# A change to a kernel

A Trainium2 kernel in raw Bass. Each change is traced through the code before it is run; then its result is given, and at the end why.

## The inputs

From the reference program:

~~~python
kernel_name = 'mk_adaln_attn_ffn_d1_seqx_r8_5a3939'
~~~

The reference program's inputs, by name, type and shape:

~~~text
x: float32 [32, 32, 512]
itok_B_0_30: int32 [32]
itok_B_0_7: int32 [32]
L0_cond_weights: float32 [32, 32, 32]
L0_attn_wq: float32 [512, 512]
L0_attn_wk: float32 [512, 512]
L0_attn_wv: float32 [512, 512]
L0_attn_wo: float32 [512, 512]
L0_cond2_W: float32 [512, 512]
L0_cond2_Wr: float32 [8, 512]
L0_cond2_A: float32 [8, 16, 512]
L0_cond2_B: float32 [8, 512, 16]
L0_ffn_up: float32 [16, 32, 128]
L0_ffn_down: float32 [16, 128, 32]
L0_ffn_perm: int32 [512]
~~~

## The kernel

This version passes the check below. Parts that the changes do not touch are left out, as marked.

~~~python
from contextlib import ExitStack
import numpy as np
import concourse.bass as bass
from concourse import mybir
F32 = mybir.dt.float32
F32R = mybir.dt.float32r
I32 = mybir.dt.int32
U32 = mybir.dt.uint32
BF16 = mybir.dt.bfloat16
ALU = mybir.AluOpType
ACT = mybir.ActivationFunctionType
AX_X = mybir.AxisListType.X
P = 128
B, T, D = 32, 32, 512
NH, HD = 32, 16
E, R = 8, 16
FH, FD, FM = 16, 32, 128
LANG_BIAS, SCALING = 5.0, 2.0
KC = D // P
# ... lines 20 to 22 left out
G = TILES // GT
N = GT * P
# ... lines 25 to 31 left out
for _name, _n in [("select", SC * T), ("pair", 2), ("pos", 1), ("expert", E), ("ident", P), ("cos", T), ("sin", T),
                  ("causal", T), ("head", HG), ("half", 2), ("pick", E), ("tie", E * E)]:
# ... lines 34 to 37 left out
def constants(weights):
    p = np.arange(P)
    c = np.zeros((P, CW), np.float32)
# ... lines 41 to 52 left out
    put("half", (p // (2 * T))[:, None] == np.arange(2)[None])
# ... lines 54 to 59 left out
def build(nc, x, xT, who, wq, wk, wv, wo, w2b, wr, wa, up, down, consts, cols, out):
    ctx = ExitStack()
    with ctx:
        def sb(name, shape, dt=F32):
            return ctx.enter_context(nc.sbuf_tensor(name, shape, dt))
        def sem(name):
            return ctx.enter_context(nc.semaphore(name))
# ... lines 67 to 86 left out
        xt = sb("xt", [P, 2, KC, N])
# ... lines 88 to 104 left out
        raw_w2b = [xt[:, r, :, :].rearrange("p c n -> p (c n)")[:, 0:WB] for r in range(2)] + [
# ... lines 106 to 129 left out
        hs = act_flat[:, 2 * N:3 * N]
# ... lines 131 to 148 left out
        zeros = rot[:, 0, 0:P]
# ... lines 150 to 153 left out
        BANKS = {"A": 2, "S": 2, "F": 4}
        rings = {r: [ctx.enter_context(nc.psum_tensor(f"ps_{r}{i}", [P, 512], F32)) for i in range(n)]
                 for r, n in BANKS.items()}
        full = {r: [sem(f"{r}{i}_full") for i in range(n)] for r, n in BANKS.items()}
        free = {r: [sem(f"{r}{i}_free") for i in range(n)] for r, n in BANKS.items()}
        def A(g, k):
            if g == 0:
                return "A", k if k < Q else k - V + 2
            return "A", 8 * g - 6 + k
        def S_at(g):
            return 8 * g if g else 2
        def cond_banks(g):
            if g == 1:
                return [("S", 2 + r) for r in range(2)]
            return [A(g, COND + r) for r in range(2)] + ([("S", r) for r in range(2)] if g == 0 else [])
        def QK(g, i):
            if g == 0:
                return Fi(("Q", "K")[i // 2], i % 2)
            return A(g, (Q, K_)[i // 2] + i % 2)
        def S_scores(g, i):
            if g == G - 1:
                return A(G, i) if i < 2 else ("S", S_at(g) + i - 2)
            if g == 0 and i < 2:
                return Fi("scores", i)
            return "S", S_at(g) + i
        def PVi(g, t):
            if g == G - 1:
                return A(G, 2 + t)
            return "S", S_at(g) + 4 + (2 if g else 1) * t
        def S_down(g, h):
            if g + 1 < G - 1:
                return "S", S_at(g + 1) + 5 + 2 * h
            return "S", S_at(G - 1) + 2 * (g - (G - 2)) + 2 + h
        F_AT = {}
        def f_fill(*names):
            for name in names:
                F_AT[name] = len(F_AT)
        f_fill(("sel",), ("Q", 0), ("Q", 1), ("K", 0), ("K", 1), ("scores", 0),
               ("scores", 1))
        f_fill(("w2", 0), ("w2", 1), ("w2", 2), ("b", 0), ("w2", 3))
        def f_ffn(g):
            f_fill((g, "LR"), (g, "LH"), (g, "W", 0), (g, "LT"))
            if g + 1 < G:
                f_fill((g, "W", 1))
            f_fill((g, "GTR"))
            f_fill(*((g, "UP", r, j) for r in range(2) for j in range(4)))
        for _g in range(G):
            if _g:
                f_ffn(_g - 1)
            if _g + 1 < G:
                f_fill((_g, "WO", 0), (_g, "WO", 1))
        f_ffn(G - 1)
        f_fill((G - 1, "UN", 1))
        def Fi(*name):
            return "F", F_AT[name]
        def Wi(g, i):
            return A(G, 6) if (g, i) == (G - 1, 1) else Fi(g, "W", i)
        def WOi(g, i):
            return A(G, 4 + i) if g == G - 1 else Fi(g, "WO", i)
        def UNi(i):
            return Fi(G - 1, "UN", 1) if i else A(G, 8)
        def Y_chunk(c):
            return A(G, 7) if c == KC - 1 else S_down(G - 1, c // 2)
        def wsel_of(g):
            return wsel[:, :, :, :].rearrange("p d r t -> p t r d")[:, GT * g:GT * g + GT, :, :]
        def vz_of(g, t):
            return vz[:, (GT * g + t) % 3, :, :, :]
        def half_at(s, r):
            return r if s == 0 else 1 - r
        def prep(name, k=0):
            return Fi(name, k)
        def wait_rope(eng, g, i):
            if (g, i) == (0, 3):
                eng.wait_ge(roped_v, 1)
            else:
                eng.wait_ge(roped, ropes_to(g, i))
        def wait_kbd(eng, g, t, c):
            s, n = kbd_at[g, t, c]
            eng.wait_ge(s, n)
        COND, Q, K_, V = 0, 2, 4, 6
        def bank(item):
            r, n = item
            return rings[r][n % BANKS[r]]
        def half_of(part, r, cs=slice(0, KC)):
            return xc[:, part, cs, :, P // 2 * r:P // 2 * r + P // 2]
        def by_half(item, chunks=KC):
            return bank(item)[:, 0:chunks * P].rearrange("p (c t n) -> p c t n", c=chunks, t=GT)
        def first_cond(h, r):
            return cond_banks(0)[2 * h + r]
        def wait_free(eng, item):
            r, n = item
            if n >= BANKS[r]:
                eng.wait_ge(free[r][n % BANKS[r]], n // BANKS[r])
        def wait_full(eng, item):
            r, n = item
            eng.wait_ge(full[r][n % BANKS[r]], n // BANKS[r] + 1)
        def wait_read(eng, item):
            r, n = item
            eng.wait_ge(free[r][n % BANKS[r]], n // BANKS[r] + 1)
# ... lines 253 to 258 left out
        def wait_scored(eng, n):
            tile, c = n // KC, n % KC
            if c == KC - 1:
                wait_full(eng, S_scores(tile // GT, 2 * (tile % GT) + 1))
            else:
                eng.wait_ge(scored, (KC - 1) * tile + c + 1)
        def wait_pv(eng, n):
            tile, c = n // 4, n % 4
            if c == 3:
                wait_full(eng, PVi(tile // GT, tile % GT))
            else:
                eng.wait_ge(pv_done, 3 * tile + c + 1)
        def s_full(item):
            return full[item[0]][item[1] % BANKS[item[0]]]
        def s_free(item):
            return free[item[0]][item[1] % BANKS[item[0]]]
        d_x = [sem(f"d_x{g}") for g in range(G)]
        d_cst, d_con, d_ids = sem("d_cst"), sem("d_con"), sem("d_ids")
        zero_ready = sem("zero_ready")
        d_w = {n: sem(f"d_{n}") for n in ("wq", "wk", "wv", "wo", "w2b", "a", "r")}
        d_wq1, d_wq2 = sem("d_wq1"), sem("d_wq2")
        d_xt = [sem(f"d_xt{g}") for g in range(G)]
        d_x1 = [sem(f"d_x1_{g}") for g in range(G)]
        d_up, d_dn = sem("d_up"), sem("d_dn")
        w_hi, w_lo, wo_lo = sem("w_hi"), sem("w_lo"), sem("wo_lo")
        d_out = [sem(f"d_out{g}") for g in range(G)]
        onehot_ready = sem("onehot_ready")
        setup = sem("setup")
        wbd_ready = sem("wbd_ready")
        prep_hi = sem("prep_hi")
# ... lines 289 to 294 stand in the diff
        kbd_v, kbd_p, kbd_a, scored = sem("kbd_v"), sem("kbd_p"), sem("kbd_a"), sem("scored")
        maxed, exped = sem("maxed"), sem("exped")
        mask_ready = sem("mask_ready")
        summed, recip, normed, turned = sem("summed"), sem("recip"), sem("normed"), sem("turned")
        pbd_a, pbd_v, pv_done = sem("pbd_a"), sem("pbd_v"), sem("pv_done")
        xc_again = sem("xc_again")
        o_hi = sem("o_hi")
        x1_hi, x1_low = sem("x1_hi"), sem("x1_low")
        gstep, gex_ready = sem("gstep"), sem("gex_ready")
        gap, gexp = sem("gap"), sem("gexp")
        hg_hi, hg_ready = sem("hg_hi"), sem("hg_ready")
        kbd_by = {"a": kbd_a, "p": kbd_p, "v": kbd_v}
        kbd_at, made = {}, {"a": 0, "p": 0, "v": 0}
        def blocks_by(g, engine, *tiles_chunks):
            for t, c in tiles_chunks:
                made[engine] += 1
                kbd_at[g, t, c] = kbd_by[engine], made[engine]
        blocks_by(0, "a", (0, 0), (0, 1), (1, 2))
        blocks_by(0, "v", (0, 2), (0, 3))
        blocks_by(0, "p", (1, 0), (1, 1), (1, 3))
        blocks_by(1, "a", (0, 0), (1, 0))
        blocks_by(1, "v", (0, 2), (1, 2))
        blocks_by(1, "p", (0, 1), (0, 3), (1, 1), (1, 3))
        for _g in range(2, G):
            blocks_by(_g, "v", (0, 0), (0, 2), (1, 0), (1, 2))
            blocks_by(_g, "p", (0, 1), (0, 3), (1, 1), (1, 3))
        x_d = x.rearrange("(g t b) c d -> g (b c) t d", g=G, t=GT)
        out_d = out.rearrange("(g c p) n -> g p c n", g=G, p=P)
        w_d = {"wq": wq, "wk": wk, "wv": wv, "wo": wo}
        block = ctx.enter_context(nc.Block())
        @block.sync
        def _(sp):
            def load_x(g):
                sp.dma_start(xs[:, g % XS, :, :], x_d[g]).then_inc(d_x[g], 16)
            def load_xt(g):
                sp.dma_start(xt[:, g % 2, :, :], xT[g]).then_inc(d_xt[g], 16)
            def load_w(name):
                sp.dma_start(raw[name], w_d[name].rearrange("(c p) k -> p c k", p=P)).then_inc(d_w[name], 16)
            sp.dma_start(cst[:, 0:EARLY], consts[:, 0:EARLY]).then_inc(d_cst, 16)
            load_x(0)
            wq_rows = wq.rearrange("(c p) k -> p c k", p=P)
            sp.dma_start(raw["wq"][:, 0:1, :], wq_rows[:, 0:1, :]).then_inc(d_w["wq"], 16)
            sp.dma_start(raw["wq"][:, 1:2, :], wq_rows[:, 1:2, :]).then_inc(d_wq1, 16)
            sp.dma_start(raw["wq"][:, 2:4, :], wq_rows[:, 2:4, :]).then_inc(d_wq2, 16)
            sp.dma_start(cst[:, EARLY:CW], consts[:, EARLY:CW]).then_inc(d_con, 16)
            load_w("wk")
            load_w("wv")
            load_x(1)
            wait_w(sp, "wk")
            load_w("wo")
            sp.dma_start(raw_a, wa.rearrange("(c p) k -> p c k", p=P)).then_inc(d_w["a"], 16)
            sp.dma_start(upw[:, :, :], up).then_inc(d_up, 16)
            sp.dma_start(dn[:, :, :], down).then_inc(d_dn, 16)
            sp.dma_start(rT[:, :, :], wr.rearrange("(c p) k -> p c k", p=P)).then_inc(d_w["r"], 16)
            for it in cond_banks(0):
                wait_full(sp, it)
            load_x(2)
            for it in cond_banks(1):
                wait_full(sp, it)
            load_x(3)
            wait_full(sp, prep("w2", KC - 1))
            load_xt(0)
            load_xt(1)
            for r in range(2):
                wait_full(sp, A(2, COND + r))
            sp.dma_start(col_no, cols).then_inc(d_cols, 16)
            for g in range(G - 1):
                for i in range(2):
                    wait_read(sp, WOi(g, i))
                sp.dma_start(out_d[g], xt[:, g % 2, :, :]).then_inc(d_x1[g], 16)
                if g + 2 < G:
                    sp.wait_ge(d_x1[g], 16)
# ... lines 367 to 378 stand in the diff
                for c in range(KC):
                    pool.indirect_dma_start(out=raw_w2b[c], out_offset=None, in_=w2b,
                                            in_offset=bass.IndirectOffsetOnAxis(
                                                ap=permc[:, c:c + 1].bitcast(U32), axis=0)
                                            ).then_inc(d_w["w2b"], 16)
            def rope(g, i):
                dst = (qr, kr)[i // 2][:, 2 * (i % 2):2 * (i % 2) + 2, :].rearrange("p c (b d) -> p (c b) d", d=T)
                rv = rot_of(g, i).rearrange("p c (b d) -> p (c b) d", d=T)
                pool.wait_ge(rot_shuf, ropes_to(g, i))
                pool.tensor_tensor(rv, rv, con("sin").unsqueeze(1).to_broadcast([P, 2 * N // T, T]),
                                   ALU.mult).then_inc(rot_sin, 1)
                pool.wait_ge(rot_sin, ropes_to(g, i))
                wait_read(pool, QK(g, i))
                pool.tensor_tensor(dst, dst, rv, ALU.add).then_inc(roped, 1)
            def k_blocks(g, t, c):
                n = 8 * g + 4 * t + c
                wait_rope(pool, g, 2 + c // 2)
                if g:
                    wait_scored(pool, n - GT * KC)
                kv = kr[:, c, P * t:P * t + P].rearrange("p (b s) -> p b s", b=BT)
                pool.tensor_tensor(
                    kbd[:, t, c, :, :].rearrange("p b (h s) -> p b h s", h=HG),
                    kv.unsqueeze(2).to_broadcast([P, BT, HG, T]),
                    con("head").unsqueeze(1).unsqueeze(3).to_broadcast([P, BT, HG, T]),
                    ALU.mult).then_inc(kbd_p, 1)
            def again(g):
                if g:
                    wait_read(pool, cond_banks(g)[0])
                else:
                    for h in range(2):
                        wait_read(pool, first_cond(h, 0))
                for part in range(2):
                    pool.tensor_copy(half_of(part, 2), half_of(part, 0)).then_inc(xc_again, 1)
            def wo_half(h):
                rows = slice(2 * h, 2 * h + 2)
# ... lines 414 to 416 left out
            def add_rows(g, *cs):
                if cs[0] == 0:
                    pool.wait_ge(rows_ready, G - 1)
                    pool.wait_ge(d_x1[g], 16)
                for c in cs:
                    wait_read(pool, S_down(g, c // 2))
                    pool.indirect_dma_start(out=out, out_offset=bass.IndirectOffsetOnAxis(
                                                ap=row_at[:, g, c:c + 1], axis=0),
                                            in_=y[:, c, :], in_offset=None, compute_op=ALU.add
                                            ).then_inc(d_out[g], 16)
# ... lines 427 to 472 left out
        def _(pe):
            def mm3(dst, hi_l, lo_l, hi_r, lo_r, start, stop, skip=False):
                pe.matmul(dst, hi_l, hi_r, start=start, stop=False, skip_group_check=skip)
                pe.matmul(dst, hi_l, lo_r, start=False, stop=False, skip_group_check=skip)
                return pe.matmul(dst, lo_l, hi_r, start=False, stop=stop, skip_group_check=skip)
            def prep_w2(k):
# ... lines 479 to 482 left out
                last.then_inc(s_full(it), 1)
            def prep_b():
# ... lines 485 to 488 left out
                last.then_inc(s_full(it), 1)
            def select():
                it = Fi("sel")
                for j in range(BT):
                    at = slice(T * j, T * j + T)
                    last = pe.matmul(bank(it)[at, 0:SC * T], onehot[:, at], wst[:, :],
                                     start=True, stop=True, skip_group_check=True)
                last.then_inc(s_full(it), 1)
            def first_conds():
                pe.wait_ge(d_x[0], 16)
                pe.wait_ge(wbd_ready, 1)
                for c in range(KC):
                    for t in range(GT):
                        for r in range(2):
                            it = first_cond(c // 2, r)
                            rows = slice(P // 2 * r, P // 2 * r + P // 2)
                            at = P * (c % 2) + P // 2 * t
                            last = pe.matmul(bank(it)[:, at:at + P // 2], xs[rows, 0, t, P * c:P * c + P],
                                             wbd[rows, t, :, :], start=True, stop=True, skip_group_check=True)
                            if t == GT - 1 and c % 2:
                                last.then_inc(s_full(it), 1)
            def cond(g, t):
# ... lines 511 to 516 left out
                for c in range(KC):
                    for r, it in enumerate(its):
                        rows = slice(P // 2 * r, P // 2 * r + P // 2)
                        at = P * c + P // 2 * t
                        last = pe.matmul(bank(it)[:, at:at + P // 2], xs[rows, g % XS, t, P * c:P * c + P],
                                         wbd[rows, t, :, :], start=True, stop=True, skip_group_check=True)
                        if t == GT - 1 and c == KC - 1:
                            last.then_inc(s_full(it), 1)
            def first_q():
# ... lines 526 to 529 left out
                for k in range(KC):
# ... lines 531 to 534 left out
                    for i, it in enumerate(its):
# ... lines 536 to 541 left out
                        if k == KC - 1:
                            last.then_inc(s_full(it), 1)
            def qk(g, name, i):
# ... lines 545 to 559 left out
                last.then_inc(s_full(it), 1)
            def v(g, t):
                it = A(g, V + t)
# ... lines 563 to 566 left out
                for k in range(KC):
                    if g == 0 and t == 0 and k % 2 == 0:
                        wait_w(pe, "wv", k // 2 + 1)
                    for r in range(2):
                        at, half = slice(P // 2 * r, P // 2 * r + P), slice(D // 2 * r, D // 2 * r + D // 2)
                        last = mm3(bank(it)[:, half], xc[:, 0, k, t, at], xc[:, 1, k, t, at],
                                   W[:, 0, k, half], W[:, 1, k, half], r == 0 and k == 0, r == 1 and k == KC - 1,
                                   skip=True)
                last.then_inc(s_full(it), 1)
            def scores(g, t):
# ... lines 577 to 581 left out
                for r, it in enumerate(its):
                    rows = slice(P // 2 * r, P // 2 * r + T)
                    pe.matmul(bank(it)[:, :], ident_b[rows, :, :],
                              mask_b[rows, :].unsqueeze(1).to_broadcast([T, NH // 2, T]),
                              start=True, stop=False, skip_group_check=True)
                wait_rope(pe, g, 3)
                for c in range(KC):
                    wait_kbd(pe, g, t, c)
                    for b in range(BT):
                        at = P * t + T * b
                        s, q = divmod(b, 2)
                        for r in range(2):
                            rows = slice(P // 2 * r, P // 2 * r + P // 2)
                            strip = T * (2 * half_at(s, r) + q)
                            last = pe.matmul(bank(its[s])[strip:strip + T, P * c:P * c + P],
                                             qr[rows, c, at:at + T], kbd[rows, t, c, b, :], start=False, stop=True,
                                             skip_group_check=True)
                        if c == KC - 1 and q:
                            last.then_inc(s_full(its[s]), 1)
                    if c < KC - 1:
                        last.then_inc(scored, 1)
            def pv(g, t, c):
                it = PVi(g, t)
                if c == 0:
                    wait_free(pe, it)
                    wait_read(pe, A(g, V + t))
# ... lines 608 to 613 left out
                for k in (2 * (c % 2), 2 * (c % 2) + 1):
                    at = P * k + P // 2 * s
                    for j in range(4):
                        last = pe.matmul(bank(it)[32 * j:32 * j + 32, at:at + P // 2],
                                         vz_of(g, t)[:, 4 * k + j, 2 * s:2 * s + 2, :],
                                         pbd_of(g, t, s)[:, 4 * k + j, :], start=True, stop=True,
                                         skip_group_check=True)
                last.then_inc(pv_done if c < KC - 1 else s_full(it), 1)
            def wo_proj(g, i):
# ... lines 623 to 633 left out
                last.then_inc(s_full(it), 1)
            def router(g):
                it = Fi(g, "LR")
# ... lines 637 to 639 left out
                for k in range(KC):
                    last = pe.matmul(bank(it)[T * k:T * k + T, 0:N], rT[:, k, :], xt[:, g % 2, k, :],
                                     start=True, stop=True, skip_group_check=True)
                last.then_inc(s_full(it), 1)
            def lora_down(g, i):
                it = Fi(g, "LH")
# ... lines 646 to 651 left out
                if i == 1:
                    last.then_inc(s_full(it), 1)
            def turn_logits(g):
                it = Fi(g, "LT")
                wait_free(pe, it)
                wait_read(pe, Fi(g, "LR"))
# ... lines 658 to 660 left out
                last.then_inc(s_full(it), 1)
            def turn_gates(g):
                it = Fi(g, "GTR")
# ... lines 664 to 668 left out
                last.then_inc(s_full(it), 1)
# ... lines 670 to 677 left out
            def experts_lora(g, i):
                it = Wi(g, i)
                pe.wait_ge(hg_ready, g + 1)
                for h in range(2):
                    c = 2 * i + h
                    last = mm3(bank(it)[:, N * h:N * h + N], bT[:, 0, P * c:P * c + P], bT[:, 1, P * c:P * c + P],
                               hg[:, 0, :], hg[:, 1, :], False, h == 1, skip=True)
                last.then_inc(s_full(it), 1)
            def ffn_up(g, r):
                wait_read(pe, Wi(g, r))
                for c in (2 * r, 2 * r + 1):
                    for j in range(4):
                        it = Fi(g, "UP", r, j)
                        if c % 2 == 0:
                            wait_free(pe, it)
                        at = slice(FD * j, FD * j + FD)
                        last = pe.matmul(bank(it)[:, N * (c % 2):N * (c % 2) + N], upw[at, c, :], x2[at, c, :],
                                         start=True, stop=True)
                        if c % 2:
                            last.then_inc(s_full(it), 1)
            def ffn_down(g, c):
                alone = g == G - 1 and c // 2 == 1
                it = Y_chunk(c) if alone else S_down(g, c // 2)
                at = 0 if alone else N * (c % 2)
                if at == 0:
                    wait_free(pe, it)
                for j in range(4):
                    if c % 2 == 0:
                        wait_read(pe, Fi(g, "UP", c // 2, j))
                for j in range(4):
                    last = pe.matmul(bank(it)[32 * j:32 * j + 32, at:at + N],
                                     dn[:, 4 * c + j, :], act[:, c // 2, j, c % 2, :],
# ... lines 710 to 736 stand in the diff
            v(0, 0)
            v(0, 1)
            cond(1, 0)
            cond(1, 1)
            pe.wait_ge(d_con, 16)
            pe.wait_ge(d_w["w2b"], 16 * KC)
            prep_w2(0)
            prep_w2(1)
            scores(0, 0)
            scores(0, 1)
            for g in range(G):
                more = g + 1 < G
                if g:
                    router(g - 1)
                    lora_down(g - 1, 0)
                    lora_down(g - 1, 1)
                    if more:
                        experts_base(g - 1, 0)
                        turn_logits(g - 1)
                    else:
                        turn_logits(g - 1)
                        experts_base(g - 1, 0)
                    experts_base(g - 1, 1)
                    experts_base(g - 1, 2)
                    if not more:
                        turn_gates(g - 1)
                    experts_base(g - 1, 3)
                if more:
                    qk(g + 1, "wq", 0)
# ... lines 766 to 821 left out
                    scores(g + 1, 0)
                wo_proj(g, 0)
                wo_proj(g, 1)
                if more:
                    scores(g + 1, 1)
                if g == 0:
                    wait_read(pe, prep("w2", KC - 1))
                    wait_read(pe, prep("b"))
                    wait_w(pe, "a", 1)
                    pe.wait_ge(d_w["r"], 16)
                    pe.wait_ge(d_up, 16)
                    pe.wait_ge(d_dn, 16)
            ffn_down(G - 2, 2)
            ffn_down(G - 2, 3)
            router(G - 1)
            lora_down(G - 1, 0)
            turn_logits(G - 1)
            lora_down(G - 1, 1)
            experts_base(G - 1, 0)
            experts_base(G - 1, 1, (0, 1))
            turn_gates(G - 1)
            experts_base(G - 1, 1, (2, 3))
            experts_base(G - 1, 2, (0,))
            experts_lora(G - 1, 0)
            experts_base(G - 1, 2, (1, 2, 3))
            ffn_up(G - 1, 0)
            experts_base(G - 1, 3)
            experts_lora(G - 1, 1)
            ffn_down(G - 1, 0)
            ffn_down(G - 1, 1)
            ffn_up(G - 1, 1)
            pe.wait_ge(unperm_ready, KC)
            pe.wait_ge(y_hi, 1)
            for i in range(2):
                unpermute(0, 0, i, first=True)
                unpermute(1, 0, i)
            wait_read(pe, S_down(G - 1, 0))
            for i in range(2):
                unpermute(0, 1, i)
# ... lines 861 to 875 stand in the diff
                return sc.activation(dst, src, ACT.Copy)
            def w_his(name, src, dst, landed, halves=(0, 1)):
                for h, got in enumerate(landed):
                    if h not in halves:
                        continue
                    if got is not None:
                        sc.wait_ge(got, 16)
                    rows = slice(KC // len(landed) * h, KC // len(landed) * h + KC // len(landed))
                    copy(dst[:, 0, rows, :], src[:, rows, :]).then_inc(w_hi, 1)
            def blocks(g):
                wait_read(sc, Fi("sel"))
                for it in cond_banks(g - 1):
                    wait_full(sc, it)
                for b in range(2):
                    i = sc.activation(wbd[:, :, b, :].rearrange("p t (r d) -> p t r d", r=BT), wsel_of(g), ACT.Copy,
                                      scale=con("pair")[:, b:b + 1])
                i.then_inc(wbd_ready, 1)
            def masks():
                sc.wait_ge(d_con, 16)
                copy(mask_b[:, :], con("causal")).then_inc(mask_ready, 1)
                for r in range(2):
                    rows = slice(P // 2 * r, P // 2 * r + T)
                    copy(ident_b[rows, :, :], con("ident")[rows, rows].unsqueeze(1).to_broadcast([T, BT, T])
                         ).then_inc(mask_ready, 1)
            def turned_hi(it, dst):
                wait_full(sc, it)
                copy(dst, bank(it)[:, :]).then_inc(prep_hi, 1)
            def cond_hi(g, r):
                it = cond_banks(g)[r]
                wait_full(sc, it)
# ... lines 906 to 915 left out
            def first_cond_hi(h, r):
                it = first_cond(h, r)
                wait_full(sc, it)
                sc.activation(half_of(0, r, slice(2 * h, 2 * h + 2)), by_half(it, 2), ACT.Copy).then_inc(xc_hi, 1)
            def v_out(g, t):
                it = A(g, V + t)
# ... lines 922 to 925 left out
                sc.activation(vz_of(g, t)[:, :, 0:4:3, :], heads, ACT.Copy, scale=con("half")[:, 0:1])
                for r in range(2):
                    last = sc.activation(vz_of(g, t)[:, :, 2 - r, :], heads[:, :, r, :], ACT.Copy,
                                         scale=con("half")[:, 1:2])
# ... lines 930 to 941 left out
            def h_out(g):
                it = Fi(g, "LH")
                wait_full(sc, it)
                copy(hs, bank(it)[:, 0:N]).then_inc(s_free(it), 1)
# ... lines 946 to 959 left out
            def gelu(g, r):
                for j in range(4):
                    it = Fi(g, "UP", r, j)
# ... lines 963 to 972 left out
            def y_out(g, i):
                it = S_down(g, i)
                wait_full(sc, it)
                if g:
                    sc.wait_ge(d_out[g - 1], 16 * KC)
                copy(y[:, 2 * i:2 * i + 2, :], bank(it)[:, :].rearrange("p (c n) -> p c n", n=N)
                     ).then_inc(s_free(it), 1)
            def y_his(i):
                wait_full(sc, WOi(G - 1, 1))
                split_hi(S_down(G - 1, i), y2[:, 0, 2 * i:2 * i + 2, :], y_hi)
            def y_hi_chunk(c):
                it = Y_chunk(c)
                wait_full(sc, it)
                copy(y2[:, 0, c, :], bank(it)[:, 0:N]).then_inc(y_hi, 1)
            def o_out(g, t):
                if g + 1 < G:
                    wait_full(sc, A(g + 1, V + t))
                split_hi(PVi(g, t), attn[:, 0, :, t, :], o_hi)
            def x1_out(g, i):
                wait_read(sc, WOi(g, i))
                copy(x1[:, 0, 2 * i:2 * i + 2, :], xt[:, g % 2, 2 * i:2 * i + 2, :]).then_inc(x1_hi, 1)
# ... lines 994 to 1062 left out
                    probs_block(g, 0, 1)
                    exp(g, 2)
                    exp(g, 3)
                    gelu_table(g - 1)
                    o_out(g, 0)
                    x2_out(g - 1, 0)
                    x2_out(g - 1, 1)
                    probs_block(g, 1, 0)
                    gelu(g - 1, 0)
                    o_out(g, 1)
                    gelu(g - 1, 1)
                    y_out(g - 1, 0)
                    exp_table()
                if more:
                    exp(g + 1, 0)
                    exp(g + 1, 1)
                x1_out(g, 0)
                if g + 2 < G:
                    wait_full(sc, WOi(g, 1))
                    cond_hi(g + 2, 0)
                x1_out(g, 1)
                if g + 2 < G:
                    cond_hi(g + 2, 1)
            y_out(G - 2, 1)
            gate_exp(G - 1)
            h_out(G - 1)
            gelu_table(G - 1)
            x2_out(G - 1, 0)
            gelu(G - 1, 0)
            y_his(0)
# ... lines 1093 to 1098 stand in the diff
            def step(ins):
                steps[0] += 1
                ins.then_inc(setup, 1)
                ve.wait_ge(setup, steps[0])
            def split_lo(it, hi, lo, s_hi, n_hi):
                ve.wait_ge(s_hi, n_hi)
                src = bank(it)[:, 0:hi.free_size()]
                if len(hi.shape) == 3:
                    src = src.rearrange("p (c n) -> p c n", n=hi.shape[-1])
                wait_full(ve, it)
                ve.tensor_tensor(lo, src, hi.bitcast(F32), ALU.subtract).then_inc(s_free(it), 1)
            def w_los(name, src, dst, n, halves=(0, 1)):
                for h in halves[:n]:
                    rows = slice(KC // n * h, KC // n * h + KC // n)
                    ve.wait_ge(w_hi, W_AT[name] + h + 1)
                    ve.tensor_tensor(dst[:, 1, rows, :], src[:, rows, :], dst[:, 0, rows, :].bitcast(F32),
                                     ALU.subtract).then_inc(w_lo, 1)
            def w2_los(*ks):
                for k in ks:
                    split_lo(prep("w2", k), WT["w2"][:, 0, k, :], WT["w2"][:, 1, k, :], prep_hi,
                             k + 1 if k < KC - 1 else KC + 1)
            def cond_lo(g, r):
                it = cond_banks(g)[r]
                ve.wait_ge(xc_hi, GT * g + r + 3)
                wait_full(ve, it)
                ve.tensor_tensor(half_of(1, r), by_half(it), half_of(0, r).bitcast(F32), ALU.subtract
                                 ).then_inc(s_free(it), 1)
            def first_cond_lo(h, r):
                it = first_cond(h, r)
                cs = slice(2 * h, 2 * h + 2)
                ve.wait_ge(xc_hi, 2 * h + r + 1)
                wait_full(ve, it)
                ve.tensor_tensor(half_of(1, r, cs), by_half(it, 2), half_of(0, r, cs).bitcast(F32), ALU.subtract
                                 ).then_inc(s_free(it), 1)
            def turn_selected():
                it = Fi("sel")
# ... lines 1135 to 1137 left out
            def blocks(g):
                wait_read(ve, Fi("sel"))
# ... lines 1140 to 1145 left out
            def rope(g, i):
# ... lines 1147 to 1155 left out
                half = HD // 2
                order = [(j + half) if j % HD < half else (j - half) for j in range(32)]
# ... lines 1158 to 1162 left out
                if (g, i) == (0, 3):
# ... lines 1164 to 1169 left out
                    ve.tensor_tensor(dst, dst, rv, ALU.add).then_inc(roped_v, 1)
# ... lines 1171 to 1190 left out
            def sums(g, i):
                n = 4 * g + i
                ve.wait_ge(exped, n + 1)
                ve.tensor_reduce(sm[:, i, :], pr[:, i, :, :], AX_X, ALU.add).then_inc(summed, 1)
# ... lines 1195 to 1210 left out
            def add_x(g, i):
                it = WOi(g, i)
                half = xt[:, g % 2, 2 * i:2 * i + 2, :]
                wait_full(ve, it)
                ve.wait_ge(d_xt[g], 16)
                ve.tensor_tensor(half, bank(it)[:, :].rearrange("p (c n) -> p c n", n=N), half, ALU.add
                                 ).then_inc(s_free(it), 1)
            def x1_lo(g, i):
                at = slice(2 * i, 2 * i + 2)
                ve.wait_ge(x1_hi, 2 * g + i + 1)
                ve.tensor_tensor(x1[:, 1, at, :], xt[:, g % 2, at, :], x1[:, 0, at, :].bitcast(F32), ALU.subtract
                                 ).then_inc(x1_low, 1)
            def unpermuter():
                wait_full(ve, A(G - 1, Q + 1))
                ve.wait_ge(d_cols, 16)
                for c in range(KC):
                    ve.tensor_scalar(unperm[:, c, :], col_no, permf[:, c:c + 1], None, ALU.is_equal
                                     ).then_inc(unperm_ready, 1)
            def y_lo_half():
                split_lo(S_down(G - 1, 0), y2[:, 0, 0:2, :], y2[:, 1, 0:2, :], y_hi, 1)
            def y_lo_chunk(c):
                it = Y_chunk(c)
                ve.wait_ge(y_hi, c)
                wait_full(ve, it)
                ve.tensor_tensor(y2[:, 1, c, :], bank(it)[:, 0:N],
                                 y2[:, 0, c, :].bitcast(F32), ALU.subtract).then_inc(y_low, 1)
            def x2_second():
                it = Wi(G - 1, 1)
                wait_full(ve, it)
                ve.tensor_copy(x2[:, 2:4, :], bank(it)[:, :].rearrange("p (c n) -> p c n", n=N)
                               ).then_inc(s_free(it), 1)
            def add_ffn(i):
                it = UNi(i)
                half = xt[:, (G - 1) % 2, 2 * i:2 * i + 2, :]
# ... lines 1245 to 1250 stand in the diff
                ve.tensor_copy(lg, bank(it)[:, 0:N]).then_inc(s_free(it), 1)
            gsteps = [0]
            def gate(ins):
                gsteps[0] += 1
                ins.then_inc(gstep, 1)
                ve.wait_ge(gstep, gsteps[0])
            def gates_top(g):
                it = Fi(g, "LT")
                wide = [P, GT, E]
                def w(v):
                    return v.unsqueeze(2).to_broadcast(wide)
                wait_full(ve, it)
                ve.tensor_tensor(L, bank(it)[:, 0:GT * E].rearrange("p (t e) -> p t e", t=GT),
                                 bias[:, GT * g:GT * g + GT, :], ALU.add).then_inc(s_free(it), 1)
                wait_read(ve, it)
                gate(ve.tensor_reduce(m1, L, AX_X, ALU.max))
                ve.tensor_tensor(odds, L, w(m1), ALU.subtract).then_inc(gap, 1)
                pairs = [P, GT, E, E]
                gate(ve.tensor_tensor(over, L.unsqueeze(2).to_broadcast(pairs), L.unsqueeze(3).to_broadcast(pairs),
                                      ALU.subtract))
                tie = con("tie").rearrange("p (e f) -> p e f", e=E).unsqueeze(1).to_broadcast(pairs)
                gate(ve.tensor_tensor(over, over, tie, ALU.is_ge))
                gate(ve.tensor_reduce(rank, over, AX_X, ALU.add))
            def gates_out(g):
                ve.wait_ge(gexp, g + 1)
                gate(ve.scalar_tensor_tensor(out=top, in0=rank, scalar=1.5, in1=odds, op0=ALU.is_lt, op1=ALU.mult))
                gate(ve.tensor_reduce(total, top, AX_X, ALU.add))
                gate(ve.reciprocal(inverse, total))
                for t in range(GT):
                    last = ve.tensor_scalar(gex[:, t, :, :], top[:, t, :].unsqueeze(2).to_broadcast([P, E, R]),
                                            inverse[:, t:t + 1], SCALING, ALU.mult, ALU.mult)
                last.then_inc(gex_ready, 1)
            def gate_h(g):
                it = Fi(g, "GTR")
                wait_full(ve, it)
                wait_read(ve, Fi(g, "LH"))
                ve.tensor_tensor(hgf, bank(it)[:, 0:N], hs, ALU.mult).then_inc(s_free(it), 1)
# ... lines 1288 to 1304 left out
            def rows_at():
                step(ve.tensor_copy(permf, permc[:, :]))
                for g in range(G - 1):
                    ve.tensor_scalar(row_at[:, g, :], permc[:, :], 1.0, float(D * g), ALU.mult, ALU.add
                                     ).then_inc(rows_ready, 1)
            ve.memset(zeros, 0.0).then_inc(zero_ready, 1)
# ... lines 1311 to 1399 left out
                    rows_at()
                    o_lo(0, 1)
                    split_lo(prep("b"), bT[:, 0, :], bT[:, 1, :], prep_hi, KC)
                    w2_los(3)
                if more:
                    max_shift(g + 1, 0)
                    max_shift(g + 1, 1)
                if g == 0:
                    w_los("a", raw_a, aT, 1)
                add_x(g, 0)
                if more:
                    sums(g + 1, 0)
                x1_lo(g, 0)
                if g + 2 == G:
                    sums(G - 1, 1)
                add_x(g, 1)
                if g + 2 < G:
                    cond_lo(g + 2, 0)
                if g + 2 == G:
                    turn(G - 1, 0)
                if g + 1 == G:
                    logits_out(g)
                x1_lo(g, 1)
                if g + 2 < G:
                    cond_lo(g + 2, 1)
            gates_top(G - 1)
            gates_out(G - 1)
            gate_h(G - 1)
            unpermuter()
            x2_second()
            y_lo_half()
# ... lines 1431 to 1437 stand in the diff
    a = {n: np.asarray(inputs[n]) for n in inputs}
    a["xT"] = a["x"].reshape(G, N, KC, P).transpose(0, 3, 2, 1)
    heads = np.array([(16 * r + 4 * c + h) * HD + d for c in range(KC) for r in range(2) for h in range(HG)
                      for d in range(HD)])
    seq_at = (BT * np.arange(TILES)[None] + (np.arange(P) // T)[:, None])
    of_row = np.broadcast_to(a["itok_B_0_30"].reshape(TILES, BT).T.reshape(1, B), (P, B))
    matrix_at = np.where(np.arange(P)[:, None] // T == np.arange(BT)[None], np.arange(P)[:, None] % T, -1).astype(np.int32)
    a["ids"] = np.concatenate([of_row, a["itok_B_0_7"][seq_at], a["L0_ffn_perm"].reshape(KC, P).T,
                               matrix_at], axis=1)
    a["L0_cond_weights"] = a["L0_cond_weights"].reshape(T, T, BT, SC).transpose(2, 0, 3, 1).reshape(P, SC * T)
    for n in ("L0_attn_wq", "L0_attn_wk"):
        a[n] = a[n][heads].T
    a["L0_attn_wv"] = a["L0_attn_wv"].T
    pairs = np.array([(16 * r + 4 * c + j) * HD + d for c in range(KC) for j in range(4) for r in range(2)
                      for d in range(HD)])
    a["L0_attn_wo"] = a["L0_attn_wo"].T[pairs]
    a["L0_cond2_Wr"] = np.pad(a["L0_cond2_Wr"].T, ((0, 0), (0, T - E)))
    a["L0_cond2_A"] = a["L0_cond2_A"].reshape(E * R, D).T
    a["w2b"] = np.concatenate([a["L0_cond2_W"], a["L0_cond2_B"].transpose(1, 0, 2).reshape(D, E * R)], axis=1)
    a["L0_ffn_up"] = a["L0_ffn_up"].reshape(KC, 4, FD, FM).transpose(1, 2, 0, 3).reshape(P, KC, FM)
    a["L0_ffn_down"] = a["L0_ffn_down"].transpose(1, 0, 2)
    return a
def kernel(**inputs):
    import concourse.bacc as _bacc
    from concourse.bass_utils import run_bass_kernel_spmd as _run
    nc = _bacc.Bacc("TRN2", target_bir_lowering=False, num_devices=1,
                     dynamic_dma_scratch_size=4096)
    arrays, args = {}, []
    def give(name, a):
        a = np.ascontiguousarray(a)
# ... lines 1468 to 1478 left out
~~~

## The check

Each version is built for the chip and then run in the instruction-level simulator with its race detector on. The run must end, and the outputs must be finite and agree with the reference within bounds. A version can fail by a data race, a semaphore race, a deadlock, NaN or inf, wrong values, a read of memory that it has not written, or a refusal by the build. The simulator fills memory that was never written with NaN and refuses most reads of bytes that still belong to an earlier tile.

## Change 1, to the kernel above

~~~diff
--- before.py
+++ after.py
@@ -289,6 +289,7 @@
         rows_ready = sem("rows_ready")
         d_cols, unperm_ready = sem("d_cols"), sem("unperm_ready")
         y_hi, y_low = sem("y_hi"), sem("y_low")
+        third_full, summed_out = sem("third_full"), sem("summed_out")
         xc_hi = sem("xc_hi")
         rot_shuf, rot_sin, roped = sem("rot_shuf"), sem("rot_sin"), sem("roped")
         rot_v, roped_v = sem("rot_v"), sem("roped_v")
@@ -367,12 +368,12 @@
                     sp.wait_ge(x1_low, 2 * g + 2)
                     wait_full(sp, Fi(g, "LR"))
                     load_xt(g + 2)
-            for i in range(2):
-                at = slice(2 * i, 2 * i + 2)
-                wait_read(sp, UNi(i))
-                sp.dma_start(out_d[G - 1][:, at, :], xt[:, (G - 1) % 2, at, :]).then_inc(d_out[G - 1], 16)
+            wait_read(sp, UNi(0))
+            sp.dma_start(out_d[G - 1][:, 0:2, :], xt[:, (G - 1) % 2, 0:2, :]).then_inc(d_out[G - 1], 16)
+            sp.wait_ge(summed_out, 1)
+            sp.dma_start(out_d[G - 1][:, 2:3, :], xt[:, (G - 1) % 2, 2:3, :]).then_inc(d_out[G - 1], 16)
             for g in range(G):
-                sp.wait_ge(d_out[g], 16 * KC if g < G - 1 else 16 * 2)
+                sp.wait_ge(d_out[g], 16 * KC if g < G - 1 else 16 * 3)
         @block.gpsimd
         def _(pool):
             def perm_rows():
@@ -710,27 +711,27 @@
                                      start=True, stop=True)
                 if c % 2 or alone:
                     last.then_inc(s_full(it), 1)
-            def unpermute(c, part, i, first=False, last=False):
+            def unpermute(c, part, i, first=False, last=False, hs=(0, 1)):
                 it = UNi(i)
                 if first:
                     wait_free(pe, it)
-                for h in range(2):
+                for h in hs:
                     o = 2 * i + h
                     ins = pe.matmul(bank(it)[:, N * h:N * h + N], unperm[:, c, P * o:P * o + P], y2[:, part, c, :],
                                     start=first and h == 0, stop=last and h == 1, skip_group_check=True)
                 if last:
-                    ins.then_inc(s_full(it), 1)
+                    ins.then_inc(s_full(it) if h else third_full, 1)
             def idle_products(n, into):
                 for _ in range(n):
-                    pe.matmul(into[:, 0:P], zeros, zeros, start=True, stop=True)
+                    pe.matmul(into[:, 0:P // 2], zeros, zeros[:, 0:P // 2], start=True, stop=True)
             pe.wait_ge(zero_ready, 1)
-            idle_products(6, rings["S"][0])
+            idle_products(9, rings["S"][0])
             pe.wait_ge(d_cst, 16)
             pe.wait_ge(onehot_ready, 1)
             select()
-            idle_products(3, rings["S"][0])
+            idle_products(4, rings["S"][0])
             first_conds()
-            idle_products(2, rings["F"][3])
+            idle_products(3, rings["F"][3])
             first_q()
             qk(0, "wk", 0)
             qk(0, "wk", 1)
@@ -861,15 +862,18 @@
                 unpermute(1, 1, i)
             ffn_down(G - 1, 2)
             ffn_down(G - 1, 3)
-            for i in range(2):
-                pe.wait_ge(y_hi, 2)
-                unpermute(2, 0, i)
-                pe.wait_ge(y_hi, 3)
-                unpermute(3, 0, i)
-                pe.wait_ge(y_low, 1)
-                unpermute(2, 1, i)
-                pe.wait_ge(y_low, 2)
-                unpermute(3, 1, i, last=True)
+            pe.wait_ge(y_hi, 2)
+            unpermute(2, 0, 0)
+            pe.wait_ge(y_hi, 3)
+            unpermute(3, 0, 0)
+            pe.wait_ge(y_low, 1)
+            unpermute(2, 1, 0)
+            pe.wait_ge(y_low, 2)
+            unpermute(3, 1, 0, last=True)
+            for h in range(2):
+                for part in range(2):
+                    unpermute(2, part, 1, hs=(h,))
+                    unpermute(3, part, 1, last=part == 1, hs=(h,))
         @block.scalar
         def _(sc):
             def copy(dst, src):
@@ -1093,6 +1097,8 @@
             gelu(G - 1, 1)
             for c in (2, 3):
                 y_hi_chunk(c)
+            sc.wait_ge(summed_out, 2)
+            sc.dma_start(out_d[G - 1][:, KC - 1:KC, :], xt[:, (G - 1) % 2, KC - 1:KC, :]).then_inc(d_out[G - 1], 16)
         @block.vector
         def _(ve):
             steps = [0]
@@ -1245,6 +1251,15 @@
                 wait_full(ve, it)
                 ve.tensor_tensor(half, bank(it)[:, :].rearrange("p (c n) -> p c n", n=N), half, ALU.add
                                  ).then_inc(s_free(it), 1)
+            def add_chunk(c):
+                it = UNi(1)
+                chunk = xt[:, (G - 1) % 2, c, :]
+                if c == KC - 1:
+                    wait_full(ve, it)
+                else:
+                    ve.wait_ge(third_full, 1)
+                ve.tensor_tensor(chunk, bank(it)[:, N * (c % 2):N * (c % 2) + N], chunk, ALU.add
+                                 ).then_inc(summed_out, 1)
             def logits_out(g):
                 it = Fi(g, "LR")
                 wait_full(ve, it)
@@ -1431,7 +1446,8 @@
             y_lo_chunk(2)
             y_lo_chunk(3)
             add_ffn(0)
-            add_ffn(1)
+            add_chunk(2)
+            add_chunk(3)
 _INS = ["x", "xT", "ids", "L0_attn_wq", "L0_attn_wk", "L0_attn_wv", "L0_attn_wo", "w2b",
         "L0_cond2_Wr", "L0_cond2_A", "L0_ffn_up", "L0_ffn_down"]
 def laid_out(inputs):
~~~

### Trace

1. Hunks in order.
   - Semaphores `third_full` and `summed_out` are added.
   - SP tail: one store of `xt` chunks 0:2 after `wait_read(sp, UNi(0))`, one store of chunk 2 after `summed_out` >= 1, and a final target of 16*3 on `d_out[G-1]`.
   - `unpermute` gains `hs`; the final increment goes to `s_full(it) if h else third_full`.
   - `idle_products` shrinks to 64 columns, with counts 9, 4 and 3.
   - PE tail: i=0 in full, then i=1 split by h.
   - ACT tail: waits `summed_out` >= 2, then stores chunk KC-1.
   - DVE: `add_chunk(2)` and `add_chunk(3)` replace `add_ffn(1)`.

2. Idle products. `zeros` is `rot[:, 0, 0:P]`, filled by `ve.memset(zeros, 0.0).then_inc(zero_ready, 1)`, and PE waits `zero_ready` >= 1. The stationary operand is [128,128] and the moving one [128,64], so the output is [128,64], matching `into[:, 0:P // 2]`. The bytes are a subset of those the old form read and wrote. Could an S[0] write strike a reader? `first_conds()` issues later on PE, and a reader of S[0] waits for the full increment attached there. MATMULs start and complete in program order, so the idle ones are done by then. F[3] first serves `("K", 0)`: F_AT gives sel 0, Q 1 and 2, K0 3, so its first full increment also comes after the three idle products. These are harmless.

3. Could a later rope overwrite `rot` while an idle product reads it? DVE's printed rope body is partly left out. The Q full increment comes from `first_q()`, after every idle product, and the reads and their ordering are of the same kind as before the change. No new address is introduced.

4. Store counts. `d_out[G-1]` receives 16 from SP for chunks 0:2, 16 from SP for chunk 2, and 16 from ACT for chunk 3, a total of 48. SP waits 16*3 = 48. Only the full sum is waited on, so no partial increment can satisfy it. Other uses of `d_out[g]` are `y_out(g)` waiting on `d_out[g-1]`, with g-1 at most G-3 in the printed calls, and the increments in `add_rows(g, ...)`, which waits on `d_x1[g]`, raised only for g up to G-2, so G-1 is not involved. The total agrees.

5. `summed_out`. DVE increments it to 1 after chunk 2 and to 2 after chunk 3. The DVE queue is strict FIFO, so 1 means chunk 2. SP reads chunk 2 while DVE may write chunk 3; those are different columns of `xt`. ACT at 2 reads chunk 3. ACT may issue an HWDGE DMA, the source is SBUF and no cast is made. The output slices 0:2, 2:3 and 3:4 cover all KC=4 chunks without overlap.

6. The removed `add_ffn(1)` also incremented `s_free(UNi(1))`, and the removed SP loop waited for it. Does another reader of that count remain? `("UN", 1)` is the last `f_fill`, so no later item of the F ring waits on its release. The old SP wait has become `summed_out`. Nothing is starved.

7. Increments in `unpermute`. For i=0, `unpermute(3, 0, 0)` has last False, and `unpermute(3, 1, 0, last=True)` uses hs=(0,1), leaving h=1 and incrementing `s_full(UNi(0))` once. For i=1:
   - h=0: (2,0), (3,0), (2,1), (3,1,last), and the last MATMUL increments `third_full` to 1.
   - h=1: the same four, and the last increments `s_full(UNi(1))`.
   
   DVE waits for `third_full` >= 1 and then for full, both reachable. PE waits for `y_hi` 2, 3 and `y_low` 1, 2 before any of this; ACT's `y_hi_chunk` and DVE's `y_lo_chunk(2)`, `(3)` precede the adds. No cycle appears.

8. Accumulation. The start flag for UNi(1) came with `unpermute(0, 0, 1, first=True)` at h=0 and cleared the bits of the whole 2 KiB bank; h=1 overwrote and set its own bits. Splitting the late products by h adds no further start, so each column half still sums eight products. Stop is now never set for h=0, which was true before (`stop=last and h == 1`), and the Trainium skill's PSUM page says that flag has no effect on the chip. Values come out complete for columns 0:256 when `third_full` fires.

9. Legality. `chunk` is [128,256] in SBUF and `bank(it)[:, N*(c%2):N*(c%2)+N]` is [128,256] in PSUM, one PSUM input. The output aliases the SBUF input exactly, as `add_ffn` did.

10. Now the moment after `third_full`. PE goes straight on:
    `for h in range(2): for part in range(2): unpermute(2, part, 1, hs=(h,)) ...`
    With h=1 it writes `bank(it)[:, N * h:N * h + N]`, columns 256:512 of UNi(1), all 128 partitions, four MATMULs. No PE wait stands between `third_full` and those four. DVE meanwhile runs
    `ve.wait_ge(third_full, 1)` and then reads `bank(it)[:, 0:256]` of the same UNi(1). N is 256 fp32, 1 KiB, so both halves lie in one 2 KiB bank, and both accesses cover all four quadrants.

11. Do disjoint columns excuse it? The Trainium skill's page on PSUM states that TensorE writing and VectorE reading one bank × quadrant at once raises `PSUM_COLLISION`, even with disjoint columns of the bank. The guard must be by bank or quadrant, not by address.

12. Could something else order them? DVE first runs `add_ffn(0)`, which waits for UNi(0) full; that increment precedes all eight i=1 MATMULs. By the skill's rough cost that add takes (120+512)/0.96, about 660 ns, while eight MATMULs of 256 columns need about 860 ns at 2.4 GHz. So `add_chunk(2)` may well start with some h=1 products left. Whatever the durations, DVE observes only `third_full`, and PE observes nothing from DVE. The pair is unordered.

13. Comparison with the old form: `add_ffn(1)` did `wait_full(ve, it)`, after every MATMUL into the bank. The printed code otherwise keeps parts released separately in separate banks: `first_cond` uses four banks, and `Y_chunk(3)` is moved to `A(G, 7)` so chunk 2 can be read alone. `add_chunk(3)` itself waits full and is ordered.

14. Weighing. Counts, stores, flags and the idle products hold. The one fault is DVE reading columns 0:256 of UNi(1) while PE writes columns 256:512 of that bank, with no semaphore between. The values would probably be right by bytes, so the expected failure is a reported PSUM bank conflict; the residual doubt is whether the detector judges this pair by bank or by bytes.

Verdict before the run: it fails with a data race (chance of passing: 25 in 100).

### Result

The version failed with a data race.

~~~text
PsumBankConflict: PSUM bank conflict (core 0): DVE READ(ps_F1) and the earlier PE WRITE(ps_F1) both use PSUM bank 5, partitions 0-31, and nothing orders them: the earlier instruction is PE instruction #1880 and engine DVE is only synchronized with PE instructions through #1876.
Prior Instruction I-2580 :  PE Matmult out=[dt.float32@ps_F1_set+256:[[512, 128], [1, 256]]] in=[dt.float32r@xc_set+1792:[[3072, 128], [1, 256]], dt.float32r@wqT_set+1920:[[4096, 128], [1, 128]]] start_tensor_calc=False stop_tensor_calc=True tile_size=(128, 128) tile_position=(0, 0)  update:S[F1_full]++1
Current Instruction I-3545 : DVE TensorTensor wait:S[third_full]>=1 out=[dt.float32@xt_set+1536:[[2048, 128], [1, 256]]] in=[dt.float32@ps_F1_set:[[512, 128], [1, 256]], dt.float32@xt_set+1536:[[2048, 128], [1, 256]]] op=AluOpType.add  update:S[summed_out]++1
~~~

## Trying a fix

Step 10 found this. The reader I-3545 is the add behind `third_full`; I-2580, PE instruction #1880, is the last write of columns 256:512 in `ps_F1`, bank 5. DVE is synchronized only through #1876, the increment of `third_full`. Each separately released half needs its own bank.

~~~diff
--- before.py
+++ after.py
@@ -204,5 +204,5 @@
                 f_fill((_g, "WO", 0), (_g, "WO", 1))
         f_ffn(G - 1)
-        f_fill((G - 1, "UN", 1))
+        f_fill((G - 1, "UN", 1), (G - 1, "UN", 2))
         def Fi(*name):
             return "F", F_AT[name]
@@ -212,5 +212,5 @@
             return A(G, 4 + i) if g == G - 1 else Fi(g, "WO", i)
         def UNi(i):
-            return Fi(G - 1, "UN", 1) if i else A(G, 8)
+            return Fi(G - 1, "UN", i) if i else A(G, 8)
         def Y_chunk(c):
             return A(G, 7) if c == KC - 1 else S_down(G - 1, c // 2)
@@ -290,5 +290,5 @@
         d_cols, unperm_ready = sem("d_cols"), sem("unperm_ready")
         y_hi, y_low = sem("y_hi"), sem("y_low")
-        third_full, summed_out = sem("third_full"), sem("summed_out")
+        summed_out = sem("summed_out")
         xc_hi = sem("xc_hi")
         rot_shuf, rot_sin, roped = sem("rot_shuf"), sem("rot_sin"), sem("roped")
@@ -713,13 +713,14 @@
                     last.then_inc(s_full(it), 1)
             def unpermute(c, part, i, first=False, last=False, hs=(0, 1)):
-                it = UNi(i)
-                if first:
-                    wait_free(pe, it)
                 for h in hs:
+                    it = UNi(i + h if i else 0)
+                    opens, closes = first and (i == 1 or h == 0), last and (i == 1 or h == 1)
+                    if opens:
+                        wait_free(pe, it)
                     o = 2 * i + h
                     ins = pe.matmul(bank(it)[:, N * h:N * h + N], unperm[:, c, P * o:P * o + P], y2[:, part, c, :],
-                                    start=first and h == 0, stop=last and h == 1, skip_group_check=True)
-                if last:
-                    ins.then_inc(s_full(it) if h else third_full, 1)
+                                    start=opens, stop=closes, skip_group_check=True)
+                    if closes:
+                        ins.then_inc(s_full(it), 1)
             def idle_products(n, into):
                 for _ in range(n):
@@ -1253,10 +1254,7 @@
                                  ).then_inc(s_free(it), 1)
             def add_chunk(c):
-                it = UNi(1)
+                it = UNi(c - 1)
                 chunk = xt[:, (G - 1) % 2, c, :]
-                if c == KC - 1:
-                    wait_full(ve, it)
-                else:
-                    ve.wait_ge(third_full, 1)
+                wait_full(ve, it)
                 ve.tensor_tensor(chunk, bank(it)[:, N * (c % 2):N * (c % 2) + N], chunk, ALU.add
                                  ).then_inc(summed_out, 1)
~~~

Chunk 2 stays in `ps_F1` and chunk 3 moves to the next F bank, so each add waits for all products in its bank. Each bank gets its own start and full increment. The new `wait_free` needs the release of `(G - 1, "UP", 1, 1)`, which `ffn_down` already awaits later. The remaining risk is an unseen wait in `gelu`, or a fault in the ACT store that the conflict hid; both seem unlikely. Chance of passing: 89 in 100.

The patched version passed the check.

The pass agrees with the reading that, with one bank for each chunk, the wait on each bank's full count puts each add behind every product in its bank; the separate banks alone order nothing. The patched version was not run on a chip. The patch cures the fault and keeps the split stores. "Each separately released half needs its own bank" is too strong: a PE wait for `add_chunk(2)` before the late h=1 products would also do, at the cost of their overlap. Given up: h=1's first product now waits for the `(G - 1, "UP", 1, 1)` release.

## Why change 1 failed

The PSUM page gives the rule: engines are kept apart by bank and quadrant, and disjoint columns do not help. A chip would be harmed wherever the accesses overlap in time: the page reports error 1004 and mostly wrong data for the reader. In the kernel before the change, `add_ffn(1)` waited for the bank's full count, after all its MATMULs.

The trace in hindsight. Steps 10 and 11 decided it: no PE wait after `third_full`, and both halves in one 2 KiB bank.

Step 14 is false where it says "The values would probably be right by bytes": the PSUM page reports that colliding reads mostly return wrong data, even at disjoint columns.

Step 12's "all eight i=1 MATMULs" holds for the late ones only; eight others for i=1 are issued earlier, making sixteen. Its timing was an estimate, and the finding did not need it.

Step 3 rested partly on DVE rope lines that are left out.

The failing run settles step 14's doubt: the detector judges this pair by bank, not by bytes. The patched version leaves the stores and their counts as they were and passes, which agrees with step 4.

To carry over. When a change releases part of a PSUM bank early to a VectorE or ScalarE reader, check whether TensorE still has writes to that bank and quadrant with no wait on the reader; separate columns do not separate them.
